# A change to a kernel

A Trainium2 kernel in Tile. Each change is traced through the code before it is run; then its result is given, and at the end why.

## The inputs

The reference program's inputs, by name, type and shape:

~~~text
L0_attn_X: float32 [2, 2048, 512]
L0_attn_ln_g: float32 [512]
L0_attn_ln_b: float32 [512]
L0_attn_Wq: float32 [512, 512]
L0_attn_bq: float32 [512]
L0_attn_Wk: float32 [512, 512]
L0_attn_bk: float32 [512]
L0_attn_Wv: float32 [512, 512]
L0_attn_bv: float32 [512]
L0_attn_Wo: float32 [512, 512]
L0_attn_bo: float32 [512]
L0_ffn_gate_up_packed: int32 [2816, 64]
L0_ffn_gate_up_scales: float16 [4, 2816]
L0_ffn_down_packed: int32 [512, 176]
L0_ffn_down_scales: float16 [11, 512]
~~~

## The kernel

This version passes the check below. Parts that the changes do not touch are left out, as marked.

~~~python
import math
from contextlib import ExitStack
from itertools import accumulate
import concourse.bass as bass
import concourse.tile as tile
from concourse import mybir
from concourse.masks import make_identity
from concourse._compat import with_exitstack
F32 = mybir.dt.float32
F32R = mybir.dt.float32r
F16 = mybir.dt.float16
BF16 = mybir.dt.bfloat16
FP8 = mybir.dt.float8e4
I32 = mybir.dt.int32
AF = mybir.ActivationFunctionType
ALU = mybir.AluOpType
AX = mybir.AxisListType
PSUM = bass.MemoryType.PSUM
DRAM = bass.MemoryType.DRAM
P = 128
D = 512
TB = 512
NB, S = 2, 2048
NT = NB * S
NBLK = NT // TB
NH, DH = 16, 32
NHG = 4
I = 1408
NIT = I // P
NOT = 2 * NIT
NG = D // P
LN_EPS = 1e-5
RMS_EPS = 1e-6
NEG = -1e30
NJ = S // TB
FIRST_A = 5
@with_exitstack
def macaron(ctx, tc, x, ln_g, ln_b, Wq, bq, Wk, bk, Wv, bv, Wo, bo,
            gu_packed, gu_scales, dn_packed, dn_scales, out):
    nc = tc.nc
    xf = x.rearrange("b s d -> (b s) d")
    outf = out.rearrange("b s d -> (b s) d")
    const = ctx.enter_context(tc.tile_pool(name="const", bufs=1))
    dram = ctx.enter_context(tc.tile_pool(name="dram", bufs=1, space=DRAM))
    sb = ctx.enter_context(tc.tile_pool(name="sb", bufs=1))
    x1_d = dram.tile([NT, D], F32, name="x1_d")
    wd_d = dram.tile([(NIT + 1) // 2, P, 4, D], F32, name="wd_d")
    q_d = dram.tile([NB, NH, 96, S], F32, name="q_d")
    k_d = dram.tile([NB, NH, 98, S], F32, name="k_d")
    v_d = dram.tile([NT, D], F32, name="v_d")
    rec_d = dram.tile([NB * NHG * NJ, 4, TB], F32, name="rec_d")
    av_d = dram.tile([2, D, NT], F32, name="av_d")
    SLOTS = dict(kt=6, qt=4, pt=6, ea=2, eh=3, ex=2)
    def quad(tag, name, dt=F32R):
        return sb.tile([P, 4, TB], dt, name=name, tag=tag, bufs=SLOTS[tag])
    def duo(tag, name, dt=F32):
        return sb.tile([P, 2, TB], dt, name=name, tag=tag, bufs=SLOTS[tag])
    def small(shape, name, dt=F32, bufs=4):
        return sb.tile(shape, dt, name=name, tag=name, bufs=bufs)
    def scratch(name):
        return sb.tile([P, 2, P], F32, name=name, tag="scratch", bufs=1)
    def row(src):
        t = sb.tile([P, D], F32, name="row", tag="row", bufs=1)
        nc.sync.dma_start(out=t, in_=src.rearrange("(o d) -> o d", o=1).broadcast_to([P, D]))
        return t
    ident = const.tile([P, P], F32, name="ident")
    make_identity(nc, ident)
    ident_b = const.tile([P, P], BF16, name="ident_b")
    make_identity(nc, ident_b)
    ones32 = const.tile([P, DH], F32, name="ones32")
    nc.vector.memset(ones32, 1.0)
    mhalf = const.tile([P, 1], F32, name="mhalf")
    nc.vector.memset(mhalf, -0.5)
    mask_qk = const.tile([P, TB], BF16, name="mask_qk")
# ... lines 75 to 77 left out
    mask_kq = const.tile([P, P], BF16, name="mask_kq")
# ... lines 79 to 81 left out
    v_gu = const.tile([P, NG, 2 * I], F32R, name="v_gu")
    s_gu = const.tile([P, NOT, NG], F32, name="s_gu")
    s_dn = const.tile([P, 4, NIT], F32, name="s_dn")
    prev = {}
    nosync = mybir.DependencyInfo(mybir.DependencyClass.NoSync, mybir.DependencyReason.DATA)
    def pin(eng, bi):
        if eng in prev:
            tc.add_manual_dep(bi.ins, prev[eng].name, nosync, reason="order")
        prev[eng] = bi.ins
    def mm(ps, lhsT, rhs, start, stop):
        pin('pe', nc.tensor.matmul(out=ps, lhsT=lhsT, rhs=rhs, start=start, stop=stop))
    def tr(ps, src, idn):
        pin('pe', nc.tensor.transpose(ps, src, idn))
    def load(out, in_):
        bi = nc.sync.dma_start(out=out, in_=in_)
        tc.add_manual_dep(bi.ins, prev['pe'].name, nosync, reason="slot")
    def run_all(gen):
        for _ in gen:
            pass
    def unpack(w4, t1, t2, by):
        shl, shr, band, bor = (ALU.logical_shift_left, ALU.logical_shift_right,
                               ALU.bitwise_and, ALU.bitwise_or)
        _, t, g, _ = w4.shape
        v1, v2 = (x.rearrange("p (t g w) -> p t g w", t=t, g=g) for x in (t1, t2))
        b = by.rearrange("p (n h w) -> p n h w", h=2, w=16)
        ts_ = nc.vector.tensor_scalar
        ts_(v1, w4, 0x08080808, 4, band, shl)
        ts_(v2, w4, 0x07070707, 2, band, shl)
        for h in range(2):
            if h:
                ts_(v1, w4, 2, 0x1C1C1C1C, shr, band)
                ts_(v2, w4, -0x7F7F7F80, None, band)
            nc.vector.tensor_tensor(b[:, :, h, :], *(x.rearrange("p (n w) -> p n w", w=16)
                                                     for x in (t1, t2)), bor)
        return by.bitcast(FP8).rearrange("p (n c) -> p n c", c=P)
    def dequant(pp, wd, ready, after_first):
        W = sb.tile([P, 2048], I32, name="W", tag="pt", bufs=SLOTS["pt"])
        Wd = sb.tile([P, 2048], I32, name="Wd", tag="pt", bufs=SLOTS["pt"])
        tmp = sb.tile([P, 2048], I32, name="tmp", tag="pt", bufs=SLOTS["pt"])
        hf = sb.tile([P, 4096], F16, name="hf", tag="pt", bufs=SLOTS["pt"])
        sc = sb.tile([P, 4096], F16, name="sc", tag="qt", bufs=SLOTS["qt"])[:NG, :2 * I]
        scp = sb.tile([P, 4096], F16, name="scp", tag="qt", bufs=SLOTS["qt"])[:NG, :2 * I]
        w = W[:, :NOT * 64].rearrange("p (t w) -> p t w", w=64)
        wdn = Wd[:, :64 * NIT].rearrange("p (t g w) -> p t g w", t=4, w=16)
        scd = hf[:NIT, 2048:2048 + D]
        ident_h = hf[:, :P]
        chunks = [range(0, 1)] + [range(i, i + 2) for i in range(1, NIT, 2)]
        src = gu_packed.rearrange("(t b h) w -> h b t w", b=64, h=2)
        def load_w(a, b):
            for part in range(2):
                for h in range(2):
                    o = part * NIT
                    nc.sync.dma_start(out=w[64 * h:64 * h + 64, o + a:o + b],
                                      in_=src[h][:, o + a:o + b])
        load_w(0, 1)
        nc.sync.dma_start(out=sc, in_=gu_scales)
        after_first()
        load_w(1, NIT)
        nc.sync.dma_start(out=scd, in_=dn_scales)
        nc.sync.dma_start(out=wdn, in_=dn_packed.rearrange("(t p) (g w) -> p t g w", p=P, w=16))
        make_identity(nc, ident_h)
        sv = scp.rearrange("g (t h b) -> g t h b", h=2, b=64)
        nc.scalar.activation(sv, sc.rearrange("g (t b h) -> g t h b", b=64, h=2), AF.Copy)
        pss = pp.tile([P, 1024], F16, name="pss", tag="mm")
        for t in range(NOT):
            tr(pss[:, NG * t:NG * t + NG], scp[:, t * P:(t + 1) * P], ident_h[:NG, :NG])
        nc.vector.tensor_copy(s_gu.rearrange("p t g -> p (t g)"), pss[:, :NOT * NG])
        psd = pp.tile([P, 1024], F16, name="psd", tag="mm")
        for t in range(4):
            tr(psd[:, 12 * t:12 * t + NIT], scd[:, t * P:(t + 1) * P], ident_h[:NIT, :NIT])
        nc.vector.tensor_copy(s_dn, psd[:, :48].rearrange("p (t i) -> p t i", i=12)[:, :, :NIT])
        yield
        for c, its in enumerate(chunks):
            n = len(its)
            o, nw = 1024 * (c % 2), 128 * n
            bys = []
            w2 = w.rearrange("p (u t) w -> p u t w", u=2)[:, :, its[0]:its[0] + n]
            by = unpack(w2.rearrange("p u t (g w) -> p u (t g) w", w=16),
                        tmp[:, o:o + nw], tmp[:, o + 256:o + 256 + nw],
                        tmp[:, o + 512:o + 512 + 2 * nw])
            o = 704 + 512 * (c % 2)
            nd = 64 * n
            byd = unpack(wdn[:, :, its[0]:its[0] + n], Wd[:, o:o + nd],
                         Wd[:, o + 128:o + 128 + nd], Wd[:, o + 256:o + 256 + 2 * nd])
            for k, it in enumerate(its):
                for part in range(2):
                    pt = pp.tile([P, 4, P], F32, name="pt", tag="mm")
                    for g in range(NG):
                        mm(pt[:, g, :], by[:, (part * n + k) * NG + g, :], ident_h, True, True)
                    ot = part * NIT + it
                    nc.scalar.activation(v_gu[:, :, ot * P:(ot + 1) * P], pt, AF.Copy, scale=64.0)
                    yield
                pt = pp.tile([P, 4, P], F32, name="pt", tag="mm")
                for t in range(4):
                    dg = hf[:, P * (1 + 4 * (it % 2) + t):P * (2 + 4 * (it % 2) + t)]
                    nc.gpsimd.tensor_scalar(dg, ident_h, s_dn[:, t, it:it + 1], None, ALU.mult)
                    mm(pt[:, t, :], byd[:, t * n + k, :], dg, True, True)
                hi, lo = (wd[it // 2][:, 2 * (it % 2) + i, :] for i in range(2))
                pt = pt.rearrange("p t o -> p (t o)")
                nc.scalar.activation(hi, pt, AF.Copy, scale=64.0)
                nc.vector.scalar_tensor_tensor(lo, in0=pt, scalar=64.0, in1=hi.bitcast(F32),
                                               op0=ALU.mult, op1=ALU.subtract)
                if it % 2 or it == NIT - 1:
                    m = 2 * (it % 2) + 2
                    nc.sync.dma_start(out=wd_d[it // 2][:, :m], in_=wd[it // 2][:, :m].bitcast(F32))
                ready[0] += 1
                yield
    def ln_scale(xs, double):
        st = small([P, 6], "st")
        nc.vector.bn_stats(st, xs)
        mv = small([P, 2], "mv")
# ... lines 193 to 200 left out
        v2 = small([P, 1], "v2")
        nc.vector.tensor_tensor(v2, r1, r1, ALU.mult)
        nc.vector.tensor_scalar(v2, v2, var, LN_EPS, ALU.mult, ALU.add)
        r2 = small([P, 1], "r2")
        nc.gpsimd.tensor_tensor(r2, v2, mhalf, ALU.pow)
        nc.vector.tensor_tensor(r2, r2, r1, ALU.mult)
        return mv, r2
    def prep(ps, xs, res, tag="qt", affine=None, before=None, last=False):
        hi, lo = quad(tag, "xhi"), quad(tag, "xlo")
        res += [hi, lo]
        xns = []
        def norm(s):
            x_ = xs(s)
            mv, r = ln_scale(x_, affine is not None)
            if affine is not None:
                xn = dst = srcv = x_
            else:
                if s % 2 == 0:
                    xns.append(duo("ex", "xn"))
                xn = xns[s // 2][:, s % 2, :]
                dst = xn.rearrange("p (g h b) -> p g h b", g=NG, h=2)
                srcv = x_.rearrange("p (g b h) -> p g h b", g=NG, h=2)
            nc.vector.tensor_scalar(dst, srcv, mv[:, 0:1], r, ALU.subtract, ALU.mult)
            return xn
        def trans(s, xn):
            c = slice(s * P, (s + 1) * P)
            pt = ps()
            pt = pt.rearrange("p (g t) -> p g t", t=P)
            for g in range(NG):
                tr(pt[:, g, :], xn[:, g * P:(g + 1) * P], ident)
                if g < NG - 1:
                    yield
            src = pt
            if affine is not None:
                gT, bT = affine
                src = xn.rearrange("p (g t) -> p g t", t=P)
                for g in range(NG):
                    nc.vector.tensor_scalar(src[:, g, :], pt[:, g, :], gT[:, g:g + 1],
                                            bT[:, g:g + 1], ALU.mult, ALU.add)
            nc.scalar.activation(hi[:, :, c], src, AF.Copy)
            eng = nc.vector if affine is None else nc.gpsimd
            eng.tensor_tensor(lo[:, :, c], src, hi[:, :, c].bitcast(F32), ALU.subtract)
            yield
        ready = []
        for s in range(4):
            if before is not None:
                yield from before(s)
            ready.append((s, norm(s)))
            if not last and s >= 1:
                yield from trans(*ready.pop(0))
        for r in ready:
            yield from trans(*r)
    def filler(gen, total, slots, start=0):
        state = [gen, -start, 0]
        def step(all_=False):
            state[1] += 1
            while state[0] is not None and (all_ or state[2] * (slots - start) < total * state[1]):
                state[2] += 1
                try:
                    next(state[0])
                except StopIteration:
                    state[0] = None
        return step
    def blk(t, b, s):
        return t[b * TB + s * P:b * TB + (s + 1) * P, :]
    def load_x(src, b):
        xt = quad("pt", "xt", F32)
        for s in range(4):
            nc.sync.dma_start(out=xt[:, s, :], in_=blk(src, b, s))
        return xt
    LAG = 2
    DN_SPLIT = (2, 1, 2, 1, 2, 1, 2, 1)
    def ffn_stream(pp, pd, wd, blocks, first, dst, fill, weights=None):
        pend = []
        def down(b, it, hp, xt, dn):
            wh, wl = (wd[it // 2][:, 2 * (it % 2) + i, :] for i in range(2))
            for s in range(4):
                c = slice(s * P, (s + 1) * P)
                if it == 0:
                    dn.append(pd.tile([P, D], F32, name=f"dn{s}", tag=f"dn{s}"))
# ... lines 281 to 296 left out
        def advance(n):
            for _ in range(n):
                if next(pend[0], 1) == 1:
                    pend.pop(0)
                    return
        cur = first
        for b in blocks:
# ... lines 304 to 306 left out
            for it in range(NIT):
                a = duo("ea", "a")
                drain = len(pend) >= LAG
                for part in range(2):
                    ot = it + part * NIT
                    acc = a[:, part, :]
                    for g in range(NG):
                        if weights and b == blocks[0]:
                            weights(it, 4 * part + g)
                        pg = pp.tile([P, TB], F32, name="pg", tag="mm")
# ... lines 317 to 339 left out
            step(True)
            cur = nxt
        for g in pend:
            run_all(g)
        return cur
    gT, bT, bqT, bkT = (const.tile([P, NG], F32, name=n) for n in ("gT", "bT", "bqT", "bkT"))
    wd = [quad("kt", f"wd{i}") for i in range((NIT + 1) // 2)]
    ws = []
    def load_weight(W, tag="pt", raw_tag="pt"):
        raw, hi, lo = quad(raw_tag, "raw", F32), quad(tag, "whi"), quad(tag, "wlo")
        load(raw, W.rearrange("(g p) d -> p g d", p=P))
        nc.scalar.activation(hi, raw, AF.Copy)
        nc.vector.tensor_tensor(lo, raw, hi.bitcast(F32), ALU.subtract)
        return hi, lo
    def normed_x1(b):
        x_ = []
        for s in range(4):
            if s % 2 == 0:
                x_.append(duo("ex", "x1"))
            nc.sync.dma_start(out=x_[-1][:, s % 2, :], in_=blk(x1_d, b, s))
        return lambda s: x_[s // 2][:, s % 2, :]
    with tc.tile_pool(name="pp1", bufs=4, space=PSUM) as pp, \
            tc.tile_pool(name="pd1", bufs=1, space=PSUM) as pd:
        def ps1():
            return pp.tile([P, TB], F32, name="ps", tag="mm")
        def fill1(b):
            if b < NBLK - 1:
                nxt = [load_x(xf, b + 1)]
                return filler(prep(ps1, lambda s: nxt[0][:, s, :], nxt), 16, 84, 40), nxt
            for W in (Wq, Wk):
                ws.append(load_weight(W))
            nxt = []
            return filler(prep(ps1, normed_x1(0), nxt, affine=(gT, bT)), 16, 84, 40), nxt
        first = []
        ready = [0]
        dq = dequant(pp, wd, ready, lambda: first.append(load_x(xf, 0)))
        next(dq)
        for t, src in ((gT, ln_g), (bT, ln_b), (bqT, bq), (bkT, bk)):
            nc.sync.dma_start(out=t, in_=src.rearrange("(g p) -> p g", p=P))
        bvb = row(bv)
        run_all(prep(ps1, lambda s: first[0][:, s, :], first))
        def weights(it, slot):
            while ready[0] <= it:
                next(dq)
            if slot % 2 and ready[0] < min(it + 3, NIT):
                next(dq)
        first = ffn_stream(pp, pd, wd, range(NBLK), first, x1_d, fill1, weights)
        run_all(dq)
    ws.append(load_weight(Wv, raw_tag="kt"))
    ones = duo("ea", "ones")
    nc.vector.memset(ones, 1.0)
    for c in range(4):
        nc.sync.dma_start(
            out=k_d[:, :, 96:98, c * TB:(c + 1) * TB].rearrange("b h r t -> (b h) r t"),
            in_=ones[:NB * NH])
    scale = 1.0 / math.sqrt(DH)
    steps = [(b, hg, j) for b in range(NB) for hg in range(NHG) for j in range(NJ)]
    EARLY = 2
    ktiles, vtiles, qtiles = {}, {}, {}
    def load_qk(i):
        b, hg, j = steps[i]
        for tiles, src, tag in ((ktiles, k_d, "kt"), (qtiles, q_d, "kt" if i < EARLY else "qt")):
            n = src.shape[2]
            t = quad(tag, "k" if src is k_d else "q")[:98]
            load(t[:n].bitcast(F32), src[b, 4 * hg:4 * hg + 4, :, j * TB:(j + 1) * TB]
                 .rearrange("h r t -> r h t"))
            tiles[steps[i]] = t
    def load_v(b, hg, i):
        t = sb.tile([P, 8, P], F32, name="v", tag="eh", bufs=SLOTS["eh"])
        load(t, v_d[b * S + i * 8 * P:b * S + (i + 1) * 8 * P, hg * P:(hg + 1) * P]
             .rearrange("(k p) d -> p k d", p=P))
        vtiles[b, hg, i] = t
    at = dict(pe=0.0, dve=0.0, act=0.0, pool=0.0)
    free = dict(pa=[0.0] * 3, st=[0.0] * 3)
    mode = [0]
    def spend(eng, cost, ready=0.0):
        at[eng] = max(at[eng], ready) + cost
        return at[eng]
    def pe_spend(cost, ready=0.0, tiled=False):
        if mode[0] and not tiled:
            cost += 87
        mode[0] = tiled
        return spend('pe', cost, ready)
    def ring(name, t):
        free[name] = free[name][1:] + [t]
    ON_POOL = {4: (0, 1, 2, 3), 8: (0, 1, 3, 4, 6), 12: (0, 1, 3, 4, 6, 7, 9, 10),
               16: (0, 1, 3, 4, 6, 7, 9, 10, 12, 13)}
    MARGIN = 0.14
    AHEAD = 2
    RAMP = 0.2
    SLACK = 0.03
    def a_cost(w):
        return 65 + w * 1.04
    def st_cost(k, n):
        return 4 * max(min(TB, P * (n - k)), 256) / 2.4
    def pv_cost(k, n):
        return 87 + min(TB, P * (n - k)) / 0.6 * (1 if k in (0, *ON_POOL[n]) else 2)
    def share(costs):
        t = list(accumulate(costs, initial=0))
        return [x / t[-1] for x in t], t[-1]
    fa, ta = share(sum(4 * a_cost(P * (qs + 1)) + 4 * j * a_cost(TB) for qs in range(4))
                   for j in range(NJ))
    fb, tb = share(sum(st_cost(k, n) + pv_cost(k, n) for k in range(n))
                   for n in range(4, 4 * NJ + 4, 4))
    lead = max(fa[j + 1] - fb[j] for j in range(NJ)) + MARGIN
    def target(x):
        if x >= fb[NJ - 1]:
            return x + lead
        j = max(j for j in range(NJ - 1) if fb[j] <= x)
        y = [fa[j + 1] + RAMP, fa[j + 2] + RAMP]
        return min(y[0] + (y[1] - y[0]) * (x - fb[j]) / (fb[j + 1] - fb[j]), x + lead)
    psums = ctx.enter_context(ExitStack())
    psA = psums.enter_context(tc.tile_pool(name="psA", bufs=3, space=PSUM))
    def pass_a():
        todo = []
        cost = 0
        for i, (b, hg, j) in enumerate(steps):
# ... lines 457 to 462 left out
            for h in range(4):
                for qs in range(4):
                    lq = qt[0:96, h, qs * P:(qs + 1) * P]
                    for c in range(j + 1):
# ... lines 467 to 470 left out
                        pa = psA.tile([P, TB], F32, name="pa", tag="pa")
# ... lines 472 to 487 left out
    def put_max(qt, mx, nch):
# ... lines 489 to 493 left out
        for _ in range(4):
            yield
        pm = psA.tile([P, TB], F32, name="pm", tag="pa")
# ... lines 497 to 512 left out
    with tc.tile_pool(name="pp2", bufs=5, space=PSUM) as pp:
        def ps2():
            return pp.tile([P, TB], F32, name="ps", tag="mm")
        ga, ra = pass_a(), None
        cur = first
        slot = [0]
        pa_ = 0.0
        EARLY_N = sum(16 * (j + 1) for j in range(EARLY))
        na = 0
        for b in range(NBLK):
            hi, lo = cur
            nxt = []
            step = lambda all_=False: None
            if b + 1 < NBLK:
                step = filler(prep(ps2, normed_x1(b + 1), nxt, affine=(gT, bT)), 16, 130)
            bb, t0 = b // NJ, (b % NJ) * TB
            def three(ps, L, R):
                k = 0
                for x_, y_ in ((0, 0), (0, 1), (1, 0)):
                    for g in range(NG):
                        mm(ps, L[x_](g), R[y_](g), k == 0, k == 3 * NG - 1)
                        k += 1
                        step()
                        ahead()
            def ahead():
                nonlocal ra, pa_, na
                if b >= FIRST_A:
                    slot[0] += 1
                    if na < EARLY_N and na * (NBLK - FIRST_A) * 144 < slot[0] * (EARLY_N + 1):
                        ra = next(ga)
                        pa_ += ra[0]
                        na += 1
# ... lines 545 to 571 left out
    psB = psums.enter_context(tc.tile_pool(name="psB", bufs=3, space=PSUM))
    psC = psums.enter_context(tc.tile_pool(name="psC", bufs=1, space=PSUM))
    load_qk(EARLY)
    for e in at:
        at[e] = 0.0
    for r in free:
        free[r] = [0.0] * 3
    def den_mm(den, src, c, start, stop):
        for h in range(4):
            mm(den[h * 32:(h + 1) * 32, c:], ones32, src[:, h, c:], start, stop)
        pe_spend((TB - c) / 0.6 + 60, 0, True)
    def on_pool(s):
        return range(0, 4 * NJ, 2) if s == steps[-1] else ON_POOL[4 * s[2] + 4]
    pos = [0]
    def pass_b():
        units = [(s, k) for s in steps for k in range(4 * (s[2] + 1))]
        state, done = {}, {}
        def scores(s, k, h):
            b, hg, j = s
            r = k - 4 * j
            q0 = P * max(r, 0)
            c0 = min(q0, TB - 256)
            kt, qt = ktiles[b, hg, k // 4], qtiles[s]
            if h == 0:
                state[s, k] = quad("pt", "p", F32), q0
            p = state[s, k][0]
            st = psB.tile([P, TB], F32, name="st", tag="st")
            mm(st[:, c0:], kt[:, h, (k % 4) * P:(k % 4 + 1) * P], qt[:, h, c0:], True, r < 0)
            t = pe_spend((TB - c0) / 2.4 + 3, free['st'][0])
            if r >= 0:
                mm(st[:, q0:q0 + P], ident_b, mask_kq, False, True)
                t = pe_spend(56)
            t = spend('act', (TB - q0) * 0.833 + 52, t + 200)
            ring('st', t + 60)
            done[s, k] = t
            pin('act', nc.scalar.activation(p[:, h, q0:], st[:, q0:], AF.Exp, scale=scale))
        def finish(s, out, den, acc):
            b, hg, j = s
            avs, dens = (out[:, i, :].bitcast(F32) for i in range(2))
            new = den is None
            if new:
                den = psC.tile([P, TB], F32, name="den", tag="den")
            den_mm(den, acc, 0, new, True)
            pin('act', nc.scalar.activation(dens, den, AF.Copy))
            r16 = small([P, 16], "r16", bufs=2)
            nc.sync.dma_start(out=r16, in_=dens.rearrange("(h r) t -> h r t", r=32)[:, 0, :]
                              .rearrange("h (c i) -> h c i", i=16))
            yield
            yield
            pin('dve', nc.vector.reciprocal(r16, r16))
            rd = rec_d[(b * NHG + hg) * NJ + j]
            nc.sync.dma_start(out=rd.rearrange("h (c i) -> (h c) i", i=16), in_=r16)
            for h in range(4):
                nc.sync.dma_start(out=dens[32 * h:32 * h + 32, :],
                                  in_=rd[h:h + 1, :].broadcast_to([32, TB]))
            for _ in range(4):
                yield
            pin('pool', nc.gpsimd.tensor_tensor(avs, avs, dens, ALU.mult))
            yield
            yield
            pin('act', nc.scalar.activation(out[:, 1, :], avs, AF.Copy))
            yield
            pin('pool', nc.gpsimd.tensor_tensor(out[:, 0, :], avs, dens, ALU.subtract))
            for i in range(2):
                nc.sync.dma_start(out=av_d[i, hg * P:(hg + 1) * P,
                                           b * S + j * TB:b * S + (j + 1) * TB],
                                  in_=out[:, 1 - i, :].bitcast(F32))
        for i in range(AHEAD):
            for h in range(4):
                yield 0, free['st'][0]
                scores(*units[i], h)
        av = den = acc = None
        late, direct = [], []
        for i, (s, k) in enumerate(units):
            pos[0] = i
            b, hg, j = s
            n = 4 * (j + 1)
# ... lines 649 to 660 left out
            if k == 0:
                av = psC.tile([P, TB], F32, name="av", tag="av")
# ... lines 663 to 667 left out
            for h in range(4):
                mm(av[h * 32:(h + 1) * 32, q0:], v[:, k % 8, h * 32:(h + 1) * 32],
                   p[:, h, q0:], k == 0, k == n - 1)
            pe_spend((TB - q0) / 0.6 + 60, ready, True)
            if k == 1 and late:
                next(late[-1])
            for _ in range(len(late) if k > 1 else len(late) - 1):
                if late and next(late[0], 1) == 1:
                    late.pop(0)
            while direct:
                den_mm(*direct.pop())
            if k == 0:
                acc = p
            elif k not in on_pool(s):
                if den is None:
                    den = psC.tile([P, TB], F32, name="den", tag="den")
                    new = True
                direct.append((den, p, q0, new, False))
                new = False
            if k == n - 1:
                out_av = duo(("ea", "ex")[j % 2], "out_av", F32R)
                pin('act', nc.scalar.activation(out_av[:, 0, :].bitcast(F32), av, AF.Copy))
                spend('act', 478, at['pe'] + 200)
            for h in range(2, 4):
                yield cost / 4, free['st'][0]
                if nxt:
                    scores(*nxt, h)
            if k and k in on_pool(s):
                spend('pool', 105 + 8.5 * (TB - q0), at['pe'])
                pin('pool', nc.gpsimd.tensor_tensor(acc[:, :, q0:], acc[:, :, q0:],
                                                    p[:, :, q0:], ALU.add))
            if k == n - 1:
                late.append(finish(s, out_av, den, acc))
        while direct:
            den_mm(*direct.pop())
        for g in late:
            run_all(g)
    def load4(b):
        xt = quad("pt", "xt", F32)
        for s in range(4):
            load(xt[:, s, :], blk(x1_d, b, s))
        at_ = [quad("qt", "at") for _ in range(2)]
        for i in range(2):
            load(at_[i].bitcast(F32), av_d[i, :, b * TB:(b + 1) * TB]
                 .rearrange("(g p) t -> p g t", p=P))
        return xt, at_
    def prep4(b, ps_, last=False):
        xt, at_ = load4(b)
        def oproj(s):
            nc.gpsimd.tensor_tensor(xt[:, s, :], xt[:, s, :], bob, ALU.add)
            ps = ps_()
            k = 0
            for a, w in ((0, 0), (0, 1), (1, 0)):
                for g in range(NG):
                    mm(ps, at_[a][:, g, s * P:(s + 1) * P], wo[w][:, g, :], k == 0, k == 11)
                    k += 1
                    if k < 12:
                        yield
            nc.vector.tensor_tensor(xt[:, s, :], xt[:, s, :], ps, ALU.add)
            yield
        nxt = [xt]
        return prep(ps_, lambda s: xt[:, s, :], nxt, tag="pt", before=oproj, last=last), nxt
    gb = pass_b()
    ra, rb = next(ga), next(gb)
    pb_ = 0.0
    pro, done = None, 0
    while ra or rb:
        if not ra and pro is None and pos[0] >= len(steps) * (2 * NJ + 2) - 15:
            bob = row(bo)
            wo = load_weight(Wo, "kt", "qt")
            pro, first = prep4(0, lambda: psA.tile([P, TB], F32, name="ps", tag="pa"), True)
            wd = [quad(t, f"wd{i}") for i, t in enumerate(("qt", "kt", "kt", "kt", "kt", "qt"))]
            for i, t in enumerate(wd):
                n = min(4, 2 * (NIT - 2 * i))
                load(t[:, :n].bitcast(F32), wd_d[i, :, :n])
        if not (ra and rb):
            go_a = bool(ra)
        else:
            gap = pa_ / ta - target(pb_ / tb)
            ea, eb = max(ra[1], at['pe']), max(rb[1], at['pe'])
            if gap < -SLACK or gap > SLACK or abs(ea - eb) < 1:
                go_a = gap < 0
            else:
                go_a = ea < eb
        if go_a:
            ra = next(ga, None)
            pa_ += ra[0] if ra else 0
        else:
            rb = next(gb, None)
            pb_ += rb[0] if rb else 0
            if pro is not None and done < 48:
                next(pro)
                done += 1
    run_all(pro)
    psums.close()
    with tc.tile_pool(name="pp4", bufs=4, space=PSUM) as pp, \
            tc.tile_pool(name="pd4", bufs=1, space=PSUM) as pd:
        def fill4(b):
            if b + 1 < NBLK:
                g, nxt = prep4(b + 1, lambda: pp.tile([P, TB], F32, name="ps", tag="mm"))
                return filler(g, 64, 84, 24), nxt
            return (lambda all_=False: None), None
        ffn_stream(pp, pd, wd, range(NBLK), first, outf, fill4)
_INS = ['L0_attn_X', 'L0_attn_ln_g', 'L0_attn_ln_b', 'L0_attn_Wq', 'L0_attn_bq', 'L0_attn_Wk',
        'L0_attn_bk', 'L0_attn_Wv', 'L0_attn_bv', 'L0_attn_Wo', 'L0_attn_bo',
        'L0_ffn_gate_up_packed', 'L0_ffn_gate_up_scales', 'L0_ffn_down_packed',
        'L0_ffn_down_scales']
_OUTS = [((2, 2048, 512), 'float32')]
def kernel(**inputs):
# ... lines 777 to 783 left out
    for name in _INS:
        a = _np.ascontiguousarray(inputs[name])
        arrays[f"in_{name}_dram"] = a
        args.append(nc.dram_tensor(f"in_{name}_dram", a.shape, _mybir.dt.from_np(a.dtype), kind="ExternalInput").ap())
    for i, (shape, dtype) in enumerate(_OUTS):
        dt = _mybir.dt.from_np(_np.dtype(dtype))
        args.append(nc.dram_tensor(f"out_{i}_dram", shape, dt, kind="ExternalOutput").ap())
# ... lines 791 to 796 left out
~~~

## The check

Each version is built for the chip and then run in the instruction-level simulator with its race detector on. The run must end, and the outputs must be finite and agree with the reference within bounds. A version can fail by a data race, a semaphore race, a deadlock, NaN or inf, wrong values, a read of memory that it has not written, or a refusal by the build. The simulator fills memory that was never written with NaN and refuses most reads of bytes that still belong to an earlier tile. Tile gives a tile its slot at its first write; tiles of one tag take their slots in the order in which the code first writes them, while other ready work may be reordered; a deadlock over slots is found when the kernel is built. The race detector takes semaphore waits and drains, with what follows from them, as order. Queue order serves between TensorE's matmuls and transposes, except in the row-tile case below; on another engine it does not order a compute instruction's write after an earlier compute instruction's read, whatever the distance. It also counts as data races, when nothing orders them, two engines on one PSUM bank and 32-partition quadrant, reads included; two matmuls from different row tiles of one tiling mode into one bank and quadrant; and two Pool instructions in which different Q7 cores both read or both write the same 16 partitions, the cores being counted from each operand's start partition. A wait on an engine's compute instruction covers its earlier compute instructions. Most reads of SBUF or PSUM bytes last written under another tensor's name are refused, padding included.

## Change 1, to the kernel above

~~~diff
--- before.py
+++ after.py
@@ -50,7 +50,7 @@
     v_d = dram.tile([NT, D], F32, name="v_d")
     rec_d = dram.tile([NB * NHG * NJ, 4, TB], F32, name="rec_d")
     av_d = dram.tile([2, D, NT], F32, name="av_d")
-    SLOTS = dict(kt=6, qt=4, pt=6, ea=2, eh=3, ex=2)
+    SLOTS = dict(kt=6, u=10, ea=2, eh=3, ex=2)
     def quad(tag, name, dt=F32R):
         return sb.tile([P, 4, TB], dt, name=name, tag=tag, bufs=SLOTS[tag])
     def duo(tag, name, dt=F32):
@@ -94,7 +94,8 @@
         pin('pe', nc.tensor.transpose(ps, src, idn))
     def load(out, in_):
         bi = nc.sync.dma_start(out=out, in_=in_)
-        tc.add_manual_dep(bi.ins, prev['pe'].name, nosync, reason="slot")
+        if 'pe' in prev:
+            tc.add_manual_dep(bi.ins, prev['pe'].name, nosync, reason="slot")
     def run_all(gen):
         for _ in gen:
             pass
@@ -115,14 +116,15 @@
                                                      for x in (t1, t2)), bor)
         return by.bitcast(FP8).rearrange("p (n c) -> p n c", c=P)
     def dequant(pp, wd, ready, after_first):
-        W = sb.tile([P, 2048], I32, name="W", tag="pt", bufs=SLOTS["pt"])
-        Wd = sb.tile([P, 2048], I32, name="Wd", tag="pt", bufs=SLOTS["pt"])
-        tmp = sb.tile([P, 2048], I32, name="tmp", tag="pt", bufs=SLOTS["pt"])
-        hf = sb.tile([P, 4096], F16, name="hf", tag="pt", bufs=SLOTS["pt"])
-        sc = sb.tile([P, 4096], F16, name="sc", tag="qt", bufs=SLOTS["qt"])[:NG, :2 * I]
-        scp = sb.tile([P, 4096], F16, name="scp", tag="qt", bufs=SLOTS["qt"])[:NG, :2 * I]
+        W = sb.tile([P, 2048], I32, name="W", tag="u", bufs=SLOTS["u"])
+        Wd = sb.tile([P, 2048], I32, name="Wd", tag="u", bufs=SLOTS["u"])
+        tmp = sb.tile([P, 2048], I32, name="tmp", tag="u", bufs=SLOTS["u"])
+        hf = sb.tile([P, 4096], F16, name="hf", tag="u", bufs=SLOTS["u"])
+        sc = sb.tile([P, 4096], F16, name="sc", tag="u", bufs=SLOTS["u"])[:NG, :2 * I]
+        scp = sb.tile([P, 4096], F16, name="scp", tag="u", bufs=SLOTS["u"])[:NG, :2 * I]
         w = W[:, :NOT * 64].rearrange("p (t w) -> p t w", w=64)
         wdn = Wd[:, :64 * NIT].rearrange("p (t g w) -> p t g w", t=4, w=16)
+        full = W[:, NOT * 64:NOT * 64 + D].bitcast(F32)
         scd = hf[:NIT, 2048:2048 + D]
         ident_h = hf[:, :P]
         chunks = [range(0, 1)] + [range(i, i + 2) for i in range(1, NIT, 2)]
@@ -133,12 +135,13 @@
                     o = part * NIT
                     nc.sync.dma_start(out=w[64 * h:64 * h + 64, o + a:o + b],
                                       in_=src[h][:, o + a:o + b])
+        nc.sync.dma_start(out=sc, in_=gu_scales)
         load_w(0, 1)
-        nc.sync.dma_start(out=sc, in_=gu_scales)
         after_first()
-        load_w(1, NIT)
         nc.sync.dma_start(out=scd, in_=dn_scales)
+        load_w(1, 3)
         nc.sync.dma_start(out=wdn, in_=dn_packed.rearrange("(t p) (g w) -> p t g w", p=P, w=16))
+        load_w(3, NIT)
         make_identity(nc, ident_h)
         sv = scp.rearrange("g (t h b) -> g t h b", h=2, b=64)
         nc.scalar.activation(sv, sc.rearrange("g (t b h) -> g t h b", b=64, h=2), AF.Copy)
@@ -146,41 +149,43 @@
         for t in range(NOT):
             tr(pss[:, NG * t:NG * t + NG], scp[:, t * P:(t + 1) * P], ident_h[:NG, :NG])
         nc.vector.tensor_copy(s_gu.rearrange("p t g -> p (t g)"), pss[:, :NOT * NG])
-        psd = pp.tile([P, 1024], F16, name="psd", tag="mm")
-        for t in range(4):
-            tr(psd[:, 12 * t:12 * t + NIT], scd[:, t * P:(t + 1) * P], ident_h[:NIT, :NIT])
-        nc.vector.tensor_copy(s_dn, psd[:, :48].rearrange("p (t i) -> p t i", i=12)[:, :, :NIT])
-        yield
         for c, its in enumerate(chunks):
             n = len(its)
             o, nw = 1024 * (c % 2), 128 * n
-            bys = []
             w2 = w.rearrange("p (u t) w -> p u t w", u=2)[:, :, its[0]:its[0] + n]
             by = unpack(w2.rearrange("p u t (g w) -> p u (t g) w", w=16),
                         tmp[:, o:o + nw], tmp[:, o + 256:o + 256 + nw],
                         tmp[:, o + 512:o + 512 + 2 * nw])
+            if c == 0:
+                yield
+                psd = pp.tile([P, 1024], F16, name="psd", tag="mm")
+                for t in range(4):
+                    tr(psd[:, 12 * t:12 * t + NIT], scd[:, t * P:(t + 1) * P],
+                       ident_h[:NIT, :NIT])
+                nc.vector.tensor_copy(
+                    s_dn, psd[:, :48].rearrange("p (t i) -> p t i", i=12)[:, :, :NIT])
             o = 704 + 512 * (c % 2)
             nd = 64 * n
             byd = unpack(wdn[:, :, its[0]:its[0] + n], Wd[:, o:o + nd],
                          Wd[:, o + 128:o + 128 + nd], Wd[:, o + 256:o + 256 + 2 * nd])
             for k, it in enumerate(its):
                 for part in range(2):
-                    pt = pp.tile([P, 4, P], F32, name="pt", tag="mm")
+                    pt = pp.tile([P, 4, P], F32, name="u", tag="mm")
                     for g in range(NG):
                         mm(pt[:, g, :], by[:, (part * n + k) * NG + g, :], ident_h, True, True)
                     ot = part * NIT + it
                     nc.scalar.activation(v_gu[:, :, ot * P:(ot + 1) * P], pt, AF.Copy, scale=64.0)
                     yield
-                pt = pp.tile([P, 4, P], F32, name="pt", tag="mm")
+                pt = pp.tile([P, 4, P], F32, name="u", tag="mm")
                 for t in range(4):
                     dg = hf[:, P * (1 + 4 * (it % 2) + t):P * (2 + 4 * (it % 2) + t)]
-                    nc.gpsimd.tensor_scalar(dg, ident_h, s_dn[:, t, it:it + 1], None, ALU.mult)
+                    nc.scalar.activation(dg, ident_h, AF.Copy, scale=s_dn[:, t, it:it + 1])
                     mm(pt[:, t, :], byd[:, t * n + k, :], dg, True, True)
                 hi, lo = (wd[it // 2][:, 2 * (it % 2) + i, :] for i in range(2))
                 pt = pt.rearrange("p t o -> p (t o)")
                 nc.scalar.activation(hi, pt, AF.Copy, scale=64.0)
-                nc.vector.scalar_tensor_tensor(lo, in0=pt, scalar=64.0, in1=hi.bitcast(F32),
-                                               op0=ALU.mult, op1=ALU.subtract)
+                nc.scalar.activation(full, pt, AF.Copy, scale=64.0)
+                nc.gpsimd.tensor_tensor(lo, full, hi.bitcast(F32), ALU.subtract)
                 if it % 2 or it == NIT - 1:
                     m = 2 * (it % 2) + 2
                     nc.sync.dma_start(out=wd_d[it // 2][:, :m], in_=wd[it // 2][:, :m].bitcast(F32))
@@ -205,7 +210,7 @@
         nc.gpsimd.tensor_tensor(r2, v2, mhalf, ALU.pow)
         nc.vector.tensor_tensor(r2, r2, r1, ALU.mult)
         return mv, r2
-    def prep(ps, xs, res, tag="qt", affine=None, before=None, last=False):
+    def prep(ps, xs, res, tag="u", affine=None, before=None, last=False):
         hi, lo = quad(tag, "xhi"), quad(tag, "xlo")
         res += [hi, lo]
         xns = []
@@ -246,7 +251,8 @@
             if before is not None:
                 yield from before(s)
             ready.append((s, norm(s)))
-            if not last and s >= 1:
+            yield
+            if not last and s >= 2:
                 yield from trans(*ready.pop(0))
         for r in ready:
             yield from trans(*r)
@@ -264,11 +270,13 @@
     def blk(t, b, s):
         return t[b * TB + s * P:b * TB + (s + 1) * P, :]
     def load_x(src, b):
-        xt = quad("pt", "xt", F32)
+        xt = quad("u", "xt", F32)
         for s in range(4):
-            nc.sync.dma_start(out=xt[:, s, :], in_=blk(src, b, s))
+            load(xt[:, s, :], blk(src, b, s))
         return xt
     LAG = 2
+    X_AT = 32
+    X0_AT = 28
     DN_SPLIT = (2, 1, 2, 1, 2, 1, 2, 1)
     def ffn_stream(pp, pd, wd, blocks, first, dst, fill, weights=None):
         pend = []
@@ -345,7 +353,7 @@
     gT, bT, bqT, bkT = (const.tile([P, NG], F32, name=n) for n in ("gT", "bT", "bqT", "bkT"))
     wd = [quad("kt", f"wd{i}") for i in range((NIT + 1) // 2)]
     ws = []
-    def load_weight(W, tag="pt", raw_tag="pt"):
+    def load_weight(W, tag="u", raw_tag="u"):
         raw, hi, lo = quad(raw_tag, "raw", F32), quad(tag, "whi"), quad(tag, "wlo")
         load(raw, W.rearrange("(g p) d -> p g d", p=P))
         nc.scalar.activation(hi, raw, AF.Copy)
@@ -356,20 +364,26 @@
         for s in range(4):
             if s % 2 == 0:
                 x_.append(duo("ex", "x1"))
-            nc.sync.dma_start(out=x_[-1][:, s % 2, :], in_=blk(x1_d, b, s))
+            load(x_[-1][:, s % 2, :], blk(x1_d, b, s))
         return lambda s: x_[s // 2][:, s % 2, :]
     with tc.tile_pool(name="pp1", bufs=4, space=PSUM) as pp, \
             tc.tile_pool(name="pd1", bufs=1, space=PSUM) as pd:
         def ps1():
             return pp.tile([P, TB], F32, name="ps", tag="mm")
+        def normed_x(b, nxt):
+            if not nxt:
+                nxt.append(load_x(xf, b))
+            yield
+            yield from prep(ps1, lambda s: nxt[0][:, s, :], nxt)
         def fill1(b):
+            nxt = []
             if b < NBLK - 1:
-                nxt = [load_x(xf, b + 1)]
-                return filler(prep(ps1, lambda s: nxt[0][:, s, :], nxt), 16, 84, 40), nxt
+                if b:
+                    nxt.append(load_x(xf, b + 1))
+                return filler(normed_x(b + 1, nxt), 21, 84, X_AT if b else X0_AT), nxt
             for W in (Wq, Wk):
                 ws.append(load_weight(W))
-            nxt = []
-            return filler(prep(ps1, normed_x1(0), nxt, affine=(gT, bT)), 16, 84, 40), nxt
+            return filler(prep(ps1, normed_x1(0), nxt, affine=(gT, bT)), 20, 84, 40), nxt
         first = []
         ready = [0]
         dq = dequant(pp, wd, ready, lambda: first.append(load_x(xf, 0)))
@@ -398,7 +412,7 @@
     ktiles, vtiles, qtiles = {}, {}, {}
     def load_qk(i):
         b, hg, j = steps[i]
-        for tiles, src, tag in ((ktiles, k_d, "kt"), (qtiles, q_d, "kt" if i < EARLY else "qt")):
+        for tiles, src, tag in ((ktiles, k_d, "kt"), (qtiles, q_d, "kt" if i < EARLY else "u")):
             n = src.shape[2]
             t = quad(tag, "k" if src is k_d else "q")[:98]
             load(t[:n].bitcast(F32), src[b, 4 * hg:4 * hg + 4, :, j * TB:(j + 1) * TB]
@@ -422,9 +436,11 @@
         return spend('pe', cost, ready)
     def ring(name, t):
         free[name] = free[name][1:] + [t]
-    ON_POOL = {4: (0, 1, 2, 3), 8: (0, 1, 3, 4, 6), 12: (0, 1, 3, 4, 6, 7, 9, 10),
-               16: (0, 1, 3, 4, 6, 7, 9, 10, 12, 13)}
-    MARGIN = 0.14
+    SUMS = {4: "0ppp", 8: "0ppdpppp", 12: "0ppdppddpppp", 16: "0ppdppddppdppppe"}
+    LASTSUM = "0ddpddpddpddpddp"
+    PRO_AT = 14
+    DEN_LAG = 3
+    MARGIN = 0.13
     AHEAD = 2
     RAMP = 0.2
     SLACK = 0.03
@@ -433,7 +449,7 @@
     def st_cost(k, n):
         return 4 * max(min(TB, P * (n - k)), 256) / 2.4
     def pv_cost(k, n):
-        return 87 + min(TB, P * (n - k)) / 0.6 * (1 if k in (0, *ON_POOL[n]) else 2)
+        return 87 + min(TB, P * (n - k)) / 0.6 * (1 + (SUMS[n][k] == 'd' and k > 0 and SUMS[n][k - 1] != 'd'))
     def share(costs):
         t = list(accumulate(costs, initial=0))
         return [x / t[-1] for x in t], t[-1]
@@ -524,7 +540,7 @@
             nxt = []
             step = lambda all_=False: None
             if b + 1 < NBLK:
-                step = filler(prep(ps2, normed_x1(b + 1), nxt, affine=(gT, bT)), 16, 130)
+                step = filler(prep(ps2, normed_x1(b + 1), nxt, affine=(gT, bT)), 20, 130)
             bb, t0 = b // NJ, (b % NJ) * TB
             def three(ps, L, R):
                 k = 0
@@ -580,8 +596,8 @@
         for h in range(4):
             mm(den[h * 32:(h + 1) * 32, c:], ones32, src[:, h, c:], start, stop)
         pe_spend((TB - c) / 0.6 + 60, 0, True)
-    def on_pool(s):
-        return range(0, 4 * NJ, 2) if s == steps[-1] else ON_POOL[4 * s[2] + 4]
+    def who(s, k):
+        return LASTSUM[k] if s == steps[-1] else SUMS[4 * s[2] + 4][k]
     pos = [0]
     def pass_b():
         units = [(s, k) for s in steps for k in range(4 * (s[2] + 1))]
@@ -591,20 +607,29 @@
             r = k - 4 * j
             q0 = P * max(r, 0)
             c0 = min(q0, TB - 256)
+            m = 1 if c0 < 256 else 2
+            if h % m:
+                return
             kt, qt = ktiles[b, hg, k // 4], qtiles[s]
             if h == 0:
-                state[s, k] = quad("pt", "p", F32), q0
+                state[s, k] = quad("u", "p", F32), q0
             p = state[s, k][0]
             st = psB.tile([P, TB], F32, name="st", tag="st")
-            mm(st[:, c0:], kt[:, h, (k % 4) * P:(k % 4 + 1) * P], qt[:, h, c0:], True, r < 0)
-            t = pe_spend((TB - c0) / 2.4 + 3, free['st'][0])
+            st = st[:, c0:].rearrange("p (o q) -> p o q", o=1) if m == 1 else \
+                st.rearrange("p (o q) -> p o q", o=2)
+            for i in range(m):
+                mm(st[:, i, :], kt[:, h + i, (k % 4) * P:(k % 4 + 1) * P], qt[:, h + i, c0:],
+                   i == 0, r < 0)
+                t = pe_spend((TB - c0) / 2.4 + 3, free['st'][0])
             if r >= 0:
-                mm(st[:, q0:q0 + P], ident_b, mask_kq, False, True)
-                t = pe_spend(56)
-            t = spend('act', (TB - q0) * 0.833 + 52, t + 200)
+                mask = mask_kq.rearrange("p (o q) -> p o q", o=1).broadcast_to([P, m, P])
+                mm(st[:, :, q0 - c0:q0 - c0 + P], ident_b, mask, False, True)
+                t = pe_spend(107)
+            t = spend('act', m * (TB - q0) * 0.833 + 52, t + 200)
             ring('st', t + 60)
             done[s, k] = t
-            pin('act', nc.scalar.activation(p[:, h, q0:], st[:, q0:], AF.Exp, scale=scale))
+            pin('act', nc.scalar.activation(p[:, h:h + m, q0:], st[:, :, q0 - c0:], AF.Exp,
+                                            scale=scale))
         def finish(s, out, den, acc):
             b, hg, j = s
             avs, dens = (out[:, i, :].bitcast(F32) for i in range(2))
@@ -640,7 +665,7 @@
             for h in range(4):
                 yield 0, free['st'][0]
                 scores(*units[i], h)
-        av = den = acc = None
+        av = den = acc = group = None
         late, direct = [], []
         for i, (s, k) in enumerate(units):
             pos[0] = i
@@ -674,16 +699,25 @@
             for _ in range(len(late) if k > 1 else len(late) - 1):
                 if late and next(late[0], 1) == 1:
                     late.pop(0)
-            while direct:
-                den_mm(*direct.pop())
+            while direct and direct[0][0] <= i:
+                den_mm(*direct.pop(0)[1:])
+            how, after = who(s, k), who(s, k + 1) if k + 1 < n else None
             if k == 0:
                 acc = p
-            elif k not in on_pool(s):
-                if den is None:
-                    den = psC.tile([P, TB], F32, name="den", tag="den")
-                    new = True
-                direct.append((den, p, q0, new, False))
-                new = False
+            elif how != "p":
+                if group is None:
+                    group = p, q0
+                else:
+                    g = group[0]
+                    spend('dve', 60 + 4.17 * (TB - q0), at['pe'])
+                    pin('dve', nc.vector.tensor_tensor(g[:, :, q0:], g[:, :, q0:], p[:, :, q0:],
+                                                       ALU.add))
+                if how == "e" or after != "d":
+                    new = den is None
+                    if new:
+                        den = psC.tile([P, TB], F32, name="den", tag="den")
+                    direct.append((i + (1 if group[0] is p or s == steps[-1] else DEN_LAG), den, *group, new, False))
+                    group = None
             if k == n - 1:
                 out_av = duo(("ea", "ex")[j % 2], "out_av", F32R)
                 pin('act', nc.scalar.activation(out_av[:, 0, :].bitcast(F32), av, AF.Copy))
@@ -692,29 +726,29 @@
                 yield cost / 4, free['st'][0]
                 if nxt:
                     scores(*nxt, h)
-            if k and k in on_pool(s):
+            if how == "p":
                 spend('pool', 105 + 8.5 * (TB - q0), at['pe'])
                 pin('pool', nc.gpsimd.tensor_tensor(acc[:, :, q0:], acc[:, :, q0:],
                                                     p[:, :, q0:], ALU.add))
             if k == n - 1:
                 late.append(finish(s, out_av, den, acc))
         while direct:
-            den_mm(*direct.pop())
+            den_mm(*direct.pop(0)[1:])
         for g in late:
             run_all(g)
     def load4(b):
-        xt = quad("pt", "xt", F32)
+        xt = quad("u", "xt", F32)
         for s in range(4):
             load(xt[:, s, :], blk(x1_d, b, s))
-        at_ = [quad("qt", "at") for _ in range(2)]
+        at_ = [quad("u", "at") for _ in range(2)]
         for i in range(2):
             load(at_[i].bitcast(F32), av_d[i, :, b * TB:(b + 1) * TB]
                  .rearrange("(g p) t -> p g t", p=P))
         return xt, at_
-    def prep4(b, ps_, last=False):
+    def prep4(b, ps_, eng, last=False):
         xt, at_ = load4(b)
         def oproj(s):
-            nc.gpsimd.tensor_tensor(xt[:, s, :], xt[:, s, :], bob, ALU.add)
+            eng.tensor_tensor(xt[:, s, :], xt[:, s, :], bob, ALU.add)
             ps = ps_()
             k = 0
             for a, w in ((0, 0), (0, 1), (1, 0)):
@@ -726,17 +760,18 @@
             nc.vector.tensor_tensor(xt[:, s, :], xt[:, s, :], ps, ALU.add)
             yield
         nxt = [xt]
-        return prep(ps_, lambda s: xt[:, s, :], nxt, tag="pt", before=oproj, last=last), nxt
+        return prep(ps_, lambda s: xt[:, s, :], nxt, tag="u", before=oproj, last=last), nxt
     gb = pass_b()
     ra, rb = next(ga), next(gb)
     pb_ = 0.0
     pro, done = None, 0
     while ra or rb:
-        if not ra and pro is None and pos[0] >= len(steps) * (2 * NJ + 2) - 15:
+        if not ra and pro is None:
             bob = row(bo)
-            wo = load_weight(Wo, "kt", "qt")
-            pro, first = prep4(0, lambda: psA.tile([P, TB], F32, name="ps", tag="pa"), True)
-            wd = [quad(t, f"wd{i}") for i, t in enumerate(("qt", "kt", "kt", "kt", "kt", "qt"))]
+            wo = load_weight(Wo, "kt", "u")
+            pro, first = prep4(0, lambda: psA.tile([P, TB], F32, name="ps", tag="pa"),
+                               nc.vector, True)
+            wd = [quad(t, f"wd{i}") for i, t in enumerate(("u", "kt", "kt", "kt", "kt", "u"))]
             for i, t in enumerate(wd):
                 n = min(4, 2 * (NIT - 2 * i))
                 load(t[:, :n].bitcast(F32), wd_d[i, :, :n])
@@ -755,7 +790,7 @@
         else:
             rb = next(gb, None)
             pb_ += rb[0] if rb else 0
-            if pro is not None and done < 48:
+            if pro is not None and done < 51 and pos[0] >= len(steps) * (2 * NJ + 2) - PRO_AT:
                 next(pro)
                 done += 1
     run_all(pro)
@@ -764,8 +799,9 @@
             tc.tile_pool(name="pd4", bufs=1, space=PSUM) as pd:
         def fill4(b):
             if b + 1 < NBLK:
-                g, nxt = prep4(b + 1, lambda: pp.tile([P, TB], F32, name="ps", tag="mm"))
-                return filler(g, 64, 84, 24), nxt
+                g, nxt = prep4(b + 1, lambda: pp.tile([P, TB], F32, name="ps", tag="mm"),
+                               nc.gpsimd)
+                return filler(g, 68, 84, 24), nxt
             return (lambda all_=False: None), None
         ffn_stream(pp, pd, wd, range(NBLK), first, outf, fill4)
 _INS = ['L0_attn_X', 'L0_attn_ln_g', 'L0_attn_ln_b', 'L0_attn_Wq', 'L0_attn_bq', 'L0_attn_Wk',
~~~

### Trace

1. Hunks in diff order.
- SLOTS: `pt` (6) and `qt` (4) merge into `u` (10), 8 KiB per partition each; the total is unchanged.
- `load`: the PE dependency is skipped while `prev` has no `'pe'`.
- `dequant`: six tiles go to `u`; new view `full` in `W`; DMA order changes; the first `yield` moves after the first unpack and `psd` behind it; `dg` moves to ScalarE; `lo` comes from GpSimd.
- `prep`: tag `u`, one extra `yield` per `s`, `trans` delayed to `s >= 2`.
- `load_x`, `normed_x1` use `load`; `load_weight` tag `u`; `normed_x` defers the block 1 load; filler totals change.
- `load_qk`: q tiles on `u`.
- `SUMS`/`LASTSUM` replace `ON_POOL`; cost terms.
- `scores`: two heads per `st` bank when `c0 == 256`; broadcast mask.
- `pass_b`: DVE group sums, `den_mm` delayed by up to `DEN_LAG`.
- `load4`/`prep4`: tag `u`, engine argument.
- Main loop: the prologue loads are issued as soon as `ra` ends; `next(pro)` is gated by `PRO_AT`.
- `fill4`: GpSimd, total 68.

2. `full`. Words 1408 to 1920 of `W` (2048 words); `w` ends at 22*64 = 1408, so there is no overlap. ScalarE writes it from `pt`, GpSimd reads it and `hi`, both SBUF, both from partition 0. It is written under `W` before each read. The output `lo` is F32R written by GpSimd, the same operand form as `eng.tensor_tensor(lo...)` in the affine `prep`; no PSUM operand reaches GpSimd. `load_w(0,1)`, `(1,3)`, `(3,11)` cover all 11 tiles. `s_dn` is written in chunk 0 before the first `dg`. `scale=s_dn[:, t, it:it+1]` is a [128,1] pointer, which the Trainium skill, ScalarE: Activation LUTs, allows.

3. Slots in the first FFN. First writes on `u`: sc, W, xt0, hf, Wd, scp, tmp, xhi, xlo: 9 of 10. sc and scp release after the `pss` transposes, leaving 7. Block 1 adds xt1, xhi1, xlo1: 10, which fits. At block 7: xt7, hi7, lo7, possibly xt6, raw, whi, wlo, raw, whi, wlo = 10, with the raws releasing at once; then the affine hi/lo make xt7, hi7, lo7, four weights, hi, lo = 9. In the projection phase: Wq, Wk, Wv (6) plus two hi/lo pairs = 10, exactly full; raw Wv is on `kt`. The old split was 6 `pt` + 4 `qt`, the same sum.

4. `prep` lag on `ex` (2 slots). norm 0,1 write duo 0; norm 2,3 write duo 1; trans 0 follows norm 2. Only two duos per call, so the delay needs no third. Yields: 4 + 16 = 20, plus 1 in `normed_x` = 21; `prep4`: 4*(12+1) + 16 = 68; prologue with `last`: 52 yields before the transposes, `done < 51` stays inside. Counts agree.

5. `scores`. For r ≤ 1: c0 = 0 or 128, m = 1, the old form. For r = 2: q0 = c0 = 256, m = 2; r = 3: q0 = 384, c0 = 256. Head h writes columns 0:256 with `start`, head h+1 columns 256:512 without. Does the second one add to stale data? The Trainium skill, PSUM — Partial Sum Buffer, states that a first matmul clears the written-bits of the whole bank over the quadrants written, so the second overwrites. The mask matmul addresses [P, 2, 128] at offset 0 or 128 in each half, where bits are set, so it accumulates; 256 columns in one bank. Exp reads `st[:, :, q0-c0:]`, [P,2,256] or [P,2,128], matching `p[:, h:h+2, q0:]`. Odd h returns early, h = 0 and 2 cover all four heads. The mask's middle step is 0, an element step within the partition.

6. Sum strings. Lengths 4, 8, 12, 16, 16. n = 12, "0ppdppddpppp": k = 3 alone, due i+1; k = 6,7 grouped, due 7+3 = 10, before the last unit 11. n = 16: k = 6,7 due 10; 9,10 single pair "dp": string indices 0:0, 1p, 2p, 3d, 4p, 5p, 6d, 7d, 8p, 9p, 10d, 11–14 p, 15e. So 10 is single, correcting the guess just made; 15 is single, due at k = 0 of the next step. `finish` of that step first advances at `k == 1`, so the `den_mm` lands before the closing one. Grouped k are all below 12 with q0 = 0 except LASTSUM 13,14: group q0 = 128, p14 added on 256:, den from 128:. Correct. First `den_mm` of each step has q0 = 0, so `start` covers all columns. The reset of `den` to None is in lines left out. `den` has one slot: the next step's first `den_mm` comes at k ≥ 4, after `finish` copied it at k = 1.

7. Prologue timing. The old guard `pos[0] >= 160 - 15`: len(steps) = 32, 32*10 = 320 units, threshold 305; the last step spans units 304 to 319. Now the allocation fires when pass A ends. Pass A leads pass B by `lead = max(fa[j+1] - fb[j]) + 0.13`, in units of one hg group. fb[0] = 0, fb[3] ≈ 0.6, fa[4] = 1, so lead is about 0.5 or more. Pass A ends (x + lead = 8) with B near 7.4 to 7.5 of 8, inside the j = 2 step of the last group (fb[2] ≈ 0.3 to fb[3] ≈ 0.6), around unit 296 to 300.

8. Count on `kt` (6) at that point. Live: K tiles j = 0..3 of the last group, 4, all read until the last step. New in code order: wo hi, lo (2), which fills 6; wd1..wd4 wait for K releases, which come from score matmuls of the last step. No later `kt` tile is needed by pass B if all K loads preceded pass A's end. wd1..4 loads sit on the sync queue, though; `finish` DMAs follow them in code, but Tile may reorder ready work, so this alone does not block.

9. Count on `u` (10). Live at that point: q of j = 2, q of j = 3, acc, p tiles in flight (current plus AHEAD 2, plus a held group): about 6 to 7. New first writes in code order: raw (released after the split), xt, at0, at1, wd0, wd5: 5 held until the prologue or FFN. `at` loads read av_d of block 0, long written. xhi/xlo are first written after pass B. With q2, q3, acc, xt, at0, at1, wd0, wd5 = 8 held, 2 slots remain for p. Program-order need: acc, p_k, p_{k+1}, p_{k+2} since scores run two ahead of the PV matmul on the pinned PE chain, plus a group tile. That is 3 non-acc p tiles: Exp of k+2, h = 0, needs a slot while p_k awaits its PV matmul, pinned after the score matmuls. Three `st` banks let PE run ahead by three scores, but p_{k+2} cannot be written until p_k frees.

10. Can it free? Order per unit (partly left out): scores h 0,1 of `nxt`, PV of k, scores h 2,3. PV k needs only two `st` banks outstanding, so p_k can free after PV and its Pool add. With a held group (k = 6,7, due 10), p6 stays through unit 10: held 9, one slot for p7..p12, but p8 and p9 must be written before PV of 7 is passed by their scores exceeding three banks: scores of 9 h 2,3 follow PV 7, scores of 8 (four banks) precede it and need p8 while p6, p7 live. That is 11 tiles. At the step boundary, old acc lives until `finish` at k = 1 while the new acc, p1, p2 are needed: q3, old acc, acc, p1, p2, five held = 10, then p3 waits for releases, borderline. The cycle depends on where pass A ends: before unit 299 (k = 7 of j = 2 starts at 292+7) gives the overflow; lines of pass_a and pass_b left out decide the exact point.

11. Forecast. Values and operands close in steps 2, 5, 6. The strongest risk is `u` exhaustion from the early prologue allocation (steps 9, 10), found at build as a slot deadlock. A builder refusal of the broadcast mask matmul ranks second.

Verdict before the run: it deadlocks (chance of passing: 35 in 100).

### Result

The version deadlocked.

~~~text
DeadlockException: Deadlock detected!
Tile st_19107 (needed by I-19108, InstMatmult from kernel.py::92) is waiting for a slot of tag 'st' (without tag= or offset=, a tile's tag is its name) of pool 'psB' (bufs=3); all of that tag's slots are held by st_19091, st_19095, st_19103.
Tile wd1_19072 (needed by I-19078, InstDMACopy from kernel.py::96) is waiting for a slot of tag 'kt' of pool 'sb' (bufs=6); all of that tag's slots are held by k_17075, k_17665, k_17794, k_18055, whi_19057, wlo_19058.
Tile p_19090 (needed by I-19094, InstActivation from kernel.py::631) is waiting for a slot of tag 'u' of pool 'sb' (bufs=10); all of that tag's slots are held by at_19067, at_19068, p_18793, p_18981, p_19024, q_17796, q_18057, wd0_19071, wd5_19076, xt_19062.
If the tiles on a line above must be live at the same time, raise bufs= for their tag or give some of them another tag.
  line 827, in kernel: with _tile.TileContext(nc, schedule_with_timeline_sim=True) as tc:
~~~

## Trying a fix

Steps 9 and 10 found it: on `u`, `q_17796`, `q_18057`, `xt_19062`, both `at`, `wd0_19071` and `wd5_19076` leave three slots, held by `p_18793`, `p_18981` and `p_19024`; `p_19090` waits. The prologue must wait until the last step, when `q_17796` is free.

~~~diff
--- before.py
+++ after.py
@@ -767,5 +767,5 @@
     pro, done = None, 0
     while ra or rb:
-        if not ra and pro is None:
+        if not ra and pro is None and pos[0] >= len(steps) * (2 * NJ + 2) - PRO_AT - 1:
             bob = row(bo)
             wo = load_weight(Wo, "kt", "u")
~~~

From unit 305 only one q lives. With it, `xt`, two `at`, `wd0` and `wd5` hold six slots, leaving four: `acc`, a group's first tile and the next two p tiles. `LASTSUM` groups drain one unit later, and the old `acc` frees at k = 1, so `u` fits exactly, with no spare. `wd5` got its slot while `wd1` waited, so the `kt` wait should not block later loads. A hidden value or race fault remains possible; passing is likely. Chance of passing: 82 in 100.

The patched version passed the check.

The run confirms that the prologue tiles fit `u` from the last step; the other hunks of change 1 passed only together, and nothing ran on a chip. It cures the fault. As `PRO_AT + 1` is 15, the old guard returns: the overlap of prologue loads with the j = 2 step is given up, also for `kt`. "must wait until the last step" is too strong: loading only `wd0` and `wd5` after the loop would free two slots. The count of four slots for `acc` and the p tiles also rests on left-out lines of `pass_b`, which place the first scores of each unit; the run bears it out only as a whole.

## Why change 1 failed

The rule comes from the message: tiles of one tag that have to be live together cannot exceed `bufs`. An Exp without a `p` slot cannot drain `st`, and `pin('pe', ...)` then holds every later matmul, including those that release a `p`. Before the change the guard (unit 305) and the split tags protected these loads: `at`, `wd0` and `wd5` sat on `qt`, away from `p`.

On a chip. The build stops while the instructions are being ordered, so no program exists and nothing reaches a chip.

The trace in hindsight. Steps 9 and 10 decided it: the prologue's tiles, two `q` and `acc` leave too little room for p6, p7 and p8. Step 6 is false at "first `den_mm` comes at k ≥ 4": in the last step `LASTSUM` groups k = 1, 2, due at k = 3; this has no bearing on the deadlock. Step 10 asks too much of p9: in the unit order it gives, only two scores of 9 precede PV 7, and two `st` banks can hold them; its count of 11 needs p8 alone. Step 7 miswrites the old guard as "160 - 15"; the code gives 320 - 15, the 305 that the step then uses. It estimated where pass A ends, and step 10 rested on left-out lines of `pass_b`; the two `q` holders bear out the j = 2 step. The step boundary that step 10 calls borderline is where the patched version issues these loads, and it builds. The `kt` loads of step 8 stay there, issued later, and the broadcast mask matmul doubted in step 11 is unchanged and passes.

To carry over. When pool tags are merged or a prefetch is issued earlier, count the long-held tiles of that tag at the new issue point and add the peak the running pipeline needs (look-ahead plus delayed readers on the pinned engine order) against `bufs`.
